# A change to a kernel

A Trainium2 kernel in raw Bass. Each change is traced through the code before it is run; then its result is given, and at the end why.

## The inputs

The reference program's inputs, by name, type and shape:

~~~text
x: float32 [32, 64, 256]
ctx_1024: float32 [32, 1601, 256]
L0_xattn_Wq: float32 [256, 256]
L0_xattn_bq: float32 [256]
L0_xattn_Wk: float32 [256, 256]
L0_xattn_bk: float32 [256]
L0_xattn_Wv: float32 [256, 256]
L0_xattn_bv: float32 [256]
L0_xattn_Wo: float32 [256, 256]
L0_xattn_bo: float32 [256]
L0_attn_Wq: float32 [256, 256]
L0_attn_Wk: float32 [256, 256]
L0_attn_Wv: float32 [256, 256]
L0_attn_Wo: float32 [256, 256]
L0_ffn_w_router: float32 [8, 256]
L0_ffn_w_gate: float32 [512, 256]
L0_ffn_w_down: float32 [8, 256, 512]
~~~

## The kernel

This version passes the check below. Parts that the changes do not touch are left out, as marked.

~~~python
from contextlib import ExitStack
import concourse.bass as bass
from concourse import mybir
F32 = mybir.dt.float32
F32R = mybir.dt.float32r
U32 = mybir.dt.uint32
ALU = mybir.AluOpType
ACT = mybir.ActivationFunctionType
AX = mybir.AxisListType
P = 128
B, TQ, C = 32, 64, 256
S = 1601
H, D = 16, 16
KC = C // P
HM = P // D
HB = HM // 2
HR = P // 2
TILES = -(-S // P)
TAIL_ROWS = S - (TILES - 1) * P
GROUP = 4
GROUPS = -(-TILES // GROUP)
SP = S + 1
VW = D + 1
PAIRS = H // 2
BP = B // 2
E, TOPK, HID = 8, 2, 512
CAPACITY = -(-(B * TQ) * 5 // (E * 4))
KH = HID // P
EPS = 1e-5
GATE_EPS = 1e-6
NEG = -1e30
SCALE = D ** -0.5
HALF_SCALE = D ** -0.25
V_USES = -(-TILES // 2)
A_USES = 8 * (GROUPS - 1) + 2
S0, S1, PV, T = ("S0",), ("S1",), ("PV",), ("T",)
D0, D1, D2 = (("D", n) for n in range(3))
def k_(g, m):
    return ("K", g, m)
def v_(u):
    return ("V", u)
def a_(g, j):
    return ("A", g, j)
SLOTS = [
# ... lines 45 to 52 left out
    [S0, a_(2, 3), D0, S1, a_(2, 4), D1, v_(5), PV, a_(2, 5), D2, T],
    [a_(2, 6), S0, S1, D0, k_(3, 0), a_(2, 7), D1, PV, k_(3, 1), D2, T],
    [S0, a_(3, 0), D0, S1, a_(3, 1), D1, v_(6), PV, D2, T],
    [S0, ("M", 0), D0, S1, ("M", 1), D1, PV, ("XT",), D2, T],
    [S0, D0, S1, PV, D1, ("Q",), D2, T],
]
YZ_ORDER = [it for slot in SLOTS for it in slot if it[0] in ("K", "A", "M", "XT", "Q")]
YZ = {it: n % 2 for n, it in enumerate(YZ_ORDER)}
assert len(YZ_ORDER) % 2 == 0
T_PE = ["o_turned", "on_turned", "cross_out", "ln2_turned", "qk", "v", "s0", "s1", "p_turned0",
        "p_turned1", "pv", "at_turned", "self_out", "ln3_turned", "router", "cumsum", "hidden",
        "down0", "down1", "down2", "down3"]
T_DVE = ["xbo", "rden", "on", "x1", "stat2", "aggr2", "eps2", "xn2", "xnT2", "s0", "s1", "smax", "pT0", "ssum", "srec", "at", "x2", "stat3",
         "aggr3", "eps3", "xn3", "xnT3", "lmax", "esum", "erec", "gates", "top8", "topi", "topf",
         "oh0", "oh1", "mask", "keep", "msum", "kept", "gk", "gsum", "geps", "grec", "comb",
         "den", "sig0", "sig1", "sig2", "sig3", "hid", "y0", "y1", "y2", "y3", "y4", "y5", "y6", "y7"]
T_ACT = ["onT0", "onT1", "qkT", "vb0", "vb1", "p", "pT1", "atT", "gexp", "hexp"]
T_POOL = ["rstd2", "kb00", "kb01", "kb10", "kb11", "ssub", "rstd3"]
T_SLOT = {n: k + (k > T_PE.index("s1")) + (k > T_PE.index("cumsum")) + (k > T_PE.index("hidden"))
          for k, n in enumerate(T_PE)}
PUT_OFF = {"xn2": ("cross_out", 1, 0), "p": ("s1", 2, 0), "ssum": ("p_turned0", 1, 0),
           "xn3": ("self_out", 1, 0), "gates": ("router", 1, 0), "sig0": ("hidden", 1, 0),
           "sig1": ("hidden", 1, 1), "sig2": ("hidden", 1, 2), "sig3": ("hidden", 2, 0),
           "hid": ("hidden", 2, 1)}
T_DRAIN = {
    "o_turned": ("dve", "on"), "on_turned": ("act", "onT1"), "cross_out": ("dve", "x1"),
    "ln2_turned": ("dve", "xnT2"), "qk": ("act", "qkT"), "v": ("act", "vb1"), "s0": ("dve", "s0"),
    "s1": ("dve", "s1"), "p_turned0": ("dve", "pT0"), "p_turned1": ("act", "pT1"),
    "pv": ("dve", "at"), "at_turned": ("act", "atT"), "self_out": ("dve", "x2"),
    "ln3_turned": ("dve", "xnT3"), "router": ("act", "gexp"), "cumsum": ("dve", "keep"),
    "hidden": ("dve", "hid"), "down0": ("dve", "y1"), "down1": ("dve", "y3"),
    "down2": ("dve", "y5"), "down3": ("dve", "y7"),
}
def rows_of(t):
    return P if t < TILES - 1 else TAIL_ROWS
def cols_of(g):
    return min(GROUP * P, SP - g * GROUP * P)
def build(nc, a, out):
    with ExitStack() as ctx:
        def sb(name, shape, dt=F32):
            return ctx.enter_context(nc.sbuf_tensor(name, shape, dt))
        def sem(name):
            return ctx.enter_context(nc.semaphore(name))
        ident = sb("ident", [P, P])
        ones = sb("ones", [P, P])
        tri = sb("tri", [P, P])
# ... lines 99 to 122 left out
        q_max = [sb(f"q_max{n}", [HR + 1, KC, 2, HB * TQ], F32R) for n in range(2)]
        v_sb = [sb(f"v_sb{n}", [P, TILES * H * VW + 2 * D]) for n in range(2)]
        probs = [sb(f"probs{n}", [P, H * TQ]) for n in range(2)]
        q_hi, q_lo = sb("q_hi", [P, KC, HB * TQ], F32R), sb("q_lo", [P, KC, HB * TQ], F32R)
# ... lines 127 to 134 left out
        o_sb = sb("o_sb", [P, 4, 2 * TQ])
        x_res = sb("x_res", [P, C])
        x_bo = x_res
        rden = sb("rden", [P, H])
        attended = sb("attended", [P, 2, C])
# ... lines 140 to 147 left out
        k_block = sb("k_block", [P, 2, KC, HB, TQ])
# ... lines 149 to 152 left out
        hexp = flat_block[:, 0:HID].rearrange("p (m t) -> p m t", t=P)
        hidden = flat_block[:, HID:2 * HID].rearrange("p (m t) -> p m t", t=P)
# ... lines 155 to 159 left out
        y_sb = xn
        s_ps = [ctx.enter_context(nc.psum_tensor(f"s_ps{n}", [P, 2, 512], F32)) for n in range(2)]
        o_ps = ctx.enter_context(nc.psum_tensor("o_ps", [P, 512], F32))
        x_ps = ctx.enter_context(nc.psum_tensor("x_ps", [P, 512], F32))
        yz_ps = [ctx.enter_context(nc.psum_tensor(f"yz_ps{n}", [P, 512], F32)) for n in range(2)]
# ... lines 165 to 170 left out
        res_in = sem("res_in")
        out_done = sem("out_done")
# ... lines 173 to 189 left out
        t_pe, t_dve, t_act, t_pool = sem("t_pe"), sem("t_dve"), sem("t_act"), sem("t_pool")
        def apart(eng):
            eng.sem_inc(wait_carrier, 1)
        def tail_wait(eng, who, name, p):
            s, names = {"pe": (t_pe, T_PE), "dve": (t_dve, T_DVE), "act": (t_act, T_ACT),
                        "pool": (t_pool, T_POOL)}[who]
            eng.wait_ge(s, p * len(names) + names.index(name) + 1)
        N_CONST, N_SPLIT, N_WEIGHTS, N_TAIL_WEIGHTS = 14, 7, 7, 8
        MOVES = 6 * 16
        block = ctx.enter_context(nc.Block())
        def run(eng, step, tail_only, begin):
            begin()
            step(eng, -2, 0, None, main=False, prep=False, qprep=True, tail=False)
            step(eng, -1, 1, None, main=False, prep=True, qprep=True, tail=False)
            step(eng, 0, 0, 0, main=True, prep=True, qprep=True, tail=False)
            step(eng, 1, 1, 0, main=True, prep=True, qprep=True, tail=False)
            with eng.Fori(1, BP - 1) as i:
                step(eng, i * 2, 0, i, main=True, prep=True, qprep=True, tail=True)
                step(eng, i * 2 + 1, 1, i, main=True, prep=True, qprep=True, tail=True)
            step(eng, B - 2, 0, BP - 1, main=True, prep=True, qprep=False, tail=True)
            step(eng, B - 1, 1, BP - 1, main=True, prep=False, qprep=False, tail=True)
            tail_only(BP - 1)
        def pieces():
            return [(t, it) for t in range(TILES) for it in SLOTS[t]]
        def tail_of_slot(c, t):
            return [n for n in T_PE if T_SLOT[n] == c * TILES + t]
        def put_off_to(c, t, j):
            return [n for n, (fill, late, k) in PUT_OFF.items()
                    if T_SLOT[fill] + late == c * TILES + t and k == j]
        def put_off_of(fill):
            return [n for n, (f, _, _) in PUT_OFF.items() if f == fill]
        xr = a["x"].rearrange("b t d -> (b t) d")
        outr = out.rearrange("b t d -> (b t) d")
        ctx_t = a["ctx_t"]
        @block.sync
        def _(sp):
            def begin():
                def load(dst, src):
                    sp.dma_start(dst, src).then_inc(weights_in, 16)
                sp.sem_inc(out_done, 16)
                load(wq[:], a["wq"].rearrange("(k p) n -> p k n", p=P))
                load(staged[0], a["wk"].rearrange("(k p) n -> p k n", p=P))
                load(staged[1], a["wv"].rearrange("(k p) n -> p k n", p=P))
                for dst, n in ((bq, "bq"), (bk, "bk"), (bv, "bv")):
                    load(dst[:], a[n])
                load(bo[:], a["bo"].partition_broadcast(P))
            def late_weights():
                for dst, n in ((wo, "wo"), (sq, "sq"), (sk, "sk"), (sv, "sv"), (so, "so"),
                               (w_router, "router"), (w_gate, "gate"), (w_down, "down")):
                    sp.dma_start(dst[:], a[n].rearrange("(k p) n -> p k n", p=P)).then_inc(tail_weights_in, 16)
            def step(sp, b, c, i, main, prep, qprep, tail):
                if qprep:
                    if main or prep:
                        sp.wait_ge(q_filled, b * 2 + 3)
                    sp.dma_start(xq[:], xr[bass.ds(b * TQ + 2 * TQ, TQ), :]).then_inc(xq_in, 16)
                if prep:
                    stack_q(sp, b + 1, 1 - c, main)
                    load_ctx(sp, b + 1, 3)
                    stack_k(sp, b + 1, 0, main)
                if qprep:
                    load_ctx(sp, b + 2, 0)
                if not main and prep:
                    late_weights()
                if prep:
                    stack_k(sp, b + 1, 1, main)
                if qprep:
                    load_ctx(sp, b + 2, 1)
                if tail and c == 1:
                    store(sp, i - 1)
                if main and c == 1:
                    load_res(sp, i)
                if prep:
                    stack_k(sp, b + 1, 2, main)
                if qprep:
                    load_ctx(sp, b + 2, 2)
                if prep:
                    stack_k(sp, b + 1, 3, main)
            def move(sp, dst, src, done):
                sp.dma_start(dst.bitcast(F32), src.bitcast(F32)).then_inc(done, 16)
            def stack_q(sp, b, c, main):
                sp.wait_ge(q_cut_step, b * 4 + 4)
                apart(sp)
                if main and not (isinstance(b, int) and b == 1):
                    sp.wait_ge(scores_ready, b * TILES - TILES)
                for hf in range(2):
                    rows = slice(hf * HR, (hf + 1) * HR)
                    move(sp, q_pair[c][0:HR, :, hf], q_hi[rows], q_in)
                    move(sp, q_pair[c][HR:P, :, hf], q_hi[rows], q_in)
                    move(sp, q_max[c][0:HR, :, hf], q_lo[rows], q_in)
            def stack_k(sp, b, gr, main):
                n = min(GROUP * P, S - gr * GROUP * P)
                cols = slice(gr * GROUP * P, gr * GROUP * P + n)
                sp.wait_ge(k_lo_made, b * 8 + gr * 2 + 2)
                apart(sp)
                if main:
                    sp.wait_ge(scores_ready, b * TILES - TILES + min(GROUP * gr + GROUP, TILES))
                for hf in range(2):
                    rows = slice(hf * HR, (hf + 1) * HR)
                    move(sp, k_pair[0:HR, :, hf, cols], k_hi[gr % 2][rows, :, 0:n], k_in[gr])
                    move(sp, k_pair[HR:P, :, hf, cols], k_lo[gr % 2][rows, :, 0:n], k_in[gr])
                    move(sp, k_one[0:HR, :, hf, cols], k_hi[gr % 2][rows, :, 0:n], k_in[gr])
            def load_ctx(sp, b, gr):
                if not (isinstance(b, int) and b == 0 and gr == 0):
                    sp.wait_ge(ctx_cut, b * GROUPS + gr)
                n = min(GROUP * P, S - gr * GROUP * P)
                sp.dma_start(ctx_raw[:, :, 0:n],
                             ctx_t[bass.ds(b * C, C), gr * GROUP * P:gr * GROUP * P + n]
                             .rearrange("(k p) s -> p k s", p=P)).then_inc(ctx_in, 16)
            def load_res(sp, p):
                sp.dma_start(x_res[:], xr[bass.ds(p * P, P), :]).then_inc(res_in, 16)
            def store(sp, p):
                tail_wait(sp, "dve", "y7", p)
                sp.dma_start(outr[bass.ds(p * P, P), :], y_sb[:]).then_inc(out_done, 16)
            def tail_only(p):
                store(sp, p)
                sp.wait_ge(out_done, 16 * BP + 16)
            staged = [hidden[:].rearrange("p (k x) n -> p k (x n)", k=KC),
                      hexp[:].rearrange("p (k x) n -> p k (x n)", k=KC)]
            run(sp, step, tail_only, begin)
        @block.gpsimd
        def _(pool):
            g = nc.gpsimd
            def begin():
                n = [0]
                def made(ins):
                    n[0] += 1
                    ins.then_inc(consts_ready, 1)
                    pool.wait_ge(consts_ready, n[0])
                made(g.memset(ones[:], 1.0))
                made(g.affine_select(out=ident[:], in_=ones[:], compare_op=ALU.is_equal, fill=0.0, base=0,
                                     pattern=[[-1, P]], channel_multiplier=1))
                made(g.affine_select(out=tri[:], in_=ones[:], compare_op=ALU.is_ge, fill=0.0, base=0,
                                     pattern=[[1, P]], channel_multiplier=-1))
                made(g.affine_select(out=head_mask[:], in_=ones[:, 0:HM], compare_op=ALU.is_ge, fill=0.0,
                                     base=0, pattern=[[-D, HM]], channel_multiplier=1))
                made(g.affine_select(out=head_mask[:], in_=head_mask[:], compare_op=ALU.is_ge, fill=0.0,
                                     base=D - 1, pattern=[[D, HM]], channel_multiplier=-1))
                made(g.tensor_tensor(block_mask[:], head_mask[:, 0:HB], head_mask[:, HB:HM], ALU.add))
                made(g.affine_select(out=half_mask[:], in_=ones[:, 0:2], compare_op=ALU.is_ge, fill=0.0,
                                     base=0, pattern=[[-TQ, 2]], channel_multiplier=1))
                made(g.affine_select(out=half_mask[:], in_=half_mask[:], compare_op=ALU.is_ge, fill=0.0,
                                     base=TQ - 1, pattern=[[TQ, 2]], channel_multiplier=-1))
                made(g.memset(causal[:], 0.0))
                for lo in (0, TQ):
                    made(g.affine_select(out=causal[lo:lo + TQ, :], in_=causal[lo:lo + TQ, :],
                                         compare_op=ALU.is_ge, fill=NEG, base=0, pattern=[[-1, TQ]],
                                         channel_multiplier=1))
                made(g.iota(iota8[:], pattern=[[1, E]], base=0, channel_multiplier=0,
                            allow_small_or_imprecise_dtypes=True))
                made(g.memset(neg_half[:], -0.5))
                made(g.memset(chosen_before[:], 0.0))
            def cut_q(b):
                v = b * 4
                pool.wait_ge(q_drained, b * 2 + 2)
                if not (isinstance(b, int) and b == 0):
                    pool.wait_ge(q_cut_step, v)
                    pool.wait_ge(q_in, b * MOVES)
                    pool.wait_ge(a_filled, b * A_USES)
                apart(pool)
                g.tensor_copy(qT_hi[:], qT[:]).then_inc(q_cut_step, 1)
                pool.wait_ge(q_cut_step, v + 1)
                spread(q_hi, qT_hi[:].bitcast(F32)).then_inc(q_cut_step, 1)
                g.tensor_tensor(qT_lo[:], qT[:], qT_hi[:].bitcast(F32), ALU.subtract).then_inc(q_cut_step, 1)
                pool.wait_ge(q_cut_step, v + 3)
                spread(q_lo, qT_lo[:]).then_inc(q_cut_step, 1)
            def spread(dst, src):
                shape = [P, KC, HB, TQ]
                mask = block_mask[:].unsqueeze(2).unsqueeze(1).to_broadcast(shape)
                return g.tensor_tensor(dst[:].rearrange("p k (h t) -> p k h t", t=TQ),
                                       src.unsqueeze(2).to_broadcast(shape), mask, ALU.mult)
            def cut_ctx(b, c, gr):
                n = cols_of(gr)
                pool.wait_ge(ctx_in, (b * GROUPS + gr + 1) * 16)
                if gr >= 2:
                    pool.wait_ge(v_filled, b * V_USES + 2 * gr - 2)
                elif not (isinstance(b, int) and b == 0):
                    pool.wait_ge(v_filled, b * V_USES - 1 + gr)
                src = ctx_raw[:, :, 0:n]
                hi, lo = ctx_hi[gr % 2][:, :, 0:n], ctx_lo[gr % 2][:, :, 0:n]
                apart(pool)
                g.tensor_copy(hi, src).then_inc(ctx_hi_made, 1)
                pool.wait_ge(ctx_hi_made, b * GROUPS + gr + 1)
                g.tensor_tensor(lo, src, hi.bitcast(F32), ALU.subtract).then_inc(ctx_cut, 1)
            def rstd(s, mv, p):
                g.tensor_tensor(mv[:, 3:4], mv[:, 2:3], neg_half[0:p, :], ALU.pow).then_inc(s, 1)
            def step(pool, b, c, i, main, prep, qprep, tail):
                if prep:
                    cut_q(b + 1)
                for t in range(TILES):
                    if prep and t in (3, 6):
                        cut_ctx(b + 1, 1 - c, t // 3 + 1)
                    if qprep and t in (9, 11):
                        cut_ctx(b + 2, c, (t - 9) // 2)
                    if qprep and t == 10:
                        pool.wait_ge(q_norm_step, b * 4 + 11)
                        rstd(q_rstd, xq_mv, TQ)
                    if tail:
                        for n in tail_of_slot(c, t):
                            tail_part(n, i - 1)
            def tail_part(n, p):
                if n in ("cross_out", "self_out"):
                    k = "2" if n == "cross_out" else "3"
                    tail_wait(pool, "dve", "eps" + k, p)
                    rstd(t_pool, t_mv, P)
                elif n == "qk":
                    tail_wait(pool, "act", "qkT", p)
                    shape = [P, HB, TQ]
                    for bb in range(2):
                        for m in range(KC):
                            src = sqkT[:, 1, m, bb * TQ:(bb + 1) * TQ]
                            g.tensor_tensor(k_block[:, bb, m], src.unsqueeze(1).to_broadcast(shape),
                                            block_mask[:].unsqueeze(2).to_broadcast(shape),
                                            ALU.mult).then_inc(t_pool, 1)
                elif n == "s1":
                    tail_wait(pool, "dve", "smax", p)
                    g.tensor_tensor(s_sb[:], s_sb[:], s_max[:].unsqueeze(2).to_broadcast([P, H, TQ]),
                                    ALU.subtract).then_inc(t_pool, 1)
            def tail_only(p):
                for n in T_PE:
                    tail_part(n, p)
            run(pool, step, tail_only, begin)
        @block.scalar
        def _(act):
            s = nc.scalar
            def begin():
                pass
            def exp_tile(b, c, t):
                par, r = (c + t) % 2, rows_of(t)
                act.wait_ge(scores_ready, b * TILES + t + 1)
                if not (isinstance(b, int) and b == 0 and t < 2):
                    act.wait_ge(pv_done, b * TILES + t - 1)
                s.activation(probs[par][0:r, :], s_ps[par][0:r].rearrange("p a n -> p (a n)"),
                             ACT.Exp).then_inc(probs_ready, 1)
            def k_part(b, gr, m):
                n = cols_of(gr)
                if m == 0:
                    if gr >= 2:
                        act.wait_ge(k_in[gr - 2], b * MOVES + MOVES)
                    elif not (isinstance(b, int) and b == 0):
                        act.wait_ge(k_in[gr + 2], b * MOVES)
                act.wait_ge(k_filled, b * 8 + gr * 2 + m + 1)
                s.activation(k_hi[gr % 2][:, m, 0:n],
                             yz_ps[YZ[("K", gr, m)]][:, 0:n], ACT.Identity,
                             bias=bk[:, m:m + 1]).then_inc(k_hi_made, 1)
            def max_part(b, c, m):
                act.wait_ge(max_turned, b * 2 + m + 1)
                s.activation(q_max[c][HR:HR + 1, m].rearrange("o h n -> o (h n)"),
                             yz_ps[YZ[("M", m)]][HR:HR + 1, :], ACT.Copy).then_inc(max_rows_made, 1)
            def v_part(b, c, u):
                act.wait_ge(v_filled, b * V_USES + u + 1)
                n = 2 if 2 * u + 1 < TILES else 1
                r = rows_of(2 * u)
                dst = v_sb[c][0:r, 2 * u * H * VW:(2 * u + n) * H * VW].rearrange("p (h d) -> p h d", d=VW)
                src = x_ps[0:r, 0:n * C].rearrange("p (h d) -> p h d", d=D)
                s.activation(dst[:, :, 0:D], src, ACT.Copy).then_inc(v_copied, 1)
            def tail_deferred(n, p):
                if n == "p":
                    tail_wait(act, "pool", "ssub", p)
                    s.activation(s_sb[:], s_sb[:], ACT.Exp).then_inc(t_act, 1)
            def tail_part(n, p):
                if n not in ("on_turned", "qk", "v", "p_turned1", "at_turned", "router", "hidden"):
                    return
                tail_wait(act, "pe", n, p)
                if n == "on_turned":
                    for k in range(KC):
                        s.activation(tT[:, k, :], x_ps[:, k * P:(k + 1) * P], ACT.Identity,
                                     bias=bv[:, k:k + 1]).then_inc(t_act, 1)
                elif n == "qk":
                    s.activation(sqkT[:].rearrange("p j k t -> p (j k t)"), x_ps[:], ACT.Copy,
                                 scale=HALF_SCALE).then_inc(t_act, 1)
                elif n == "v":
                    src = x_ps[:].rearrange("p (b q h d) -> p (b q) h d", b=2, q=PAIRS, h=2)
                    for h in range(2):
                        dst = v_block[:].rearrange("p b q h d -> p (b q) h d")
                        s.activation(dst[:, :, h, :], src[:, :, h, :], ACT.Copy,
                                     scale=half_mask[:, h:h + 1]).then_inc(t_act, 1)
                elif n == "p_turned1":
                    s.activation(pT[:, 4:8, :], x_ps[:].rearrange("p (q t) -> p q t", q=4),
                                 ACT.Copy).then_inc(t_act, 1)
                elif n == "at_turned":
                    s.activation(tT[:], x_ps[:, 0:KC * P].rearrange("p (k t) -> p k t", k=KC),
                                 ACT.Copy).then_inc(t_act, 1)
                elif n == "router":
                    tail_wait(act, "dve", "lmax", p)
                    s.activation(gate[:, 0, :], x_ps[:, 0:E], ACT.Exp, bias=gcol[:, 0:1]).then_inc(t_act, 1)
                elif n == "hidden":
                    s.activation(hexp[:].rearrange("p m t -> p (m t)"), x_ps[:], ACT.Exp,
                                 scale=-1.0).then_inc(t_act, 1)
            def step(act, b, c, i, main, prep, qprep, tail):
                if not main and not prep:
                    act.wait_ge(weights_in, 16 * N_WEIGHTS)
                    act.wait_ge(consts_ready, N_CONST)
                for t, it in pieces():
                    if it == S1 and main:
                        exp_tile(b, c, t)
                    elif it[0] == "K" and prep:
                        k_part(b + 1, it[1], it[2])
                    elif it[0] == "M" and prep:
                        max_part(b + 1, 1 - c, it[1])
                    elif it[0] == "V" and prep:
                        if it[1] == 0 and not main:
                            act.wait_ge(split_ready, N_SPLIT)
                        v_part(b + 1, 1 - c, it[1])
                    elif it[0] == "D" and tail:
                        for n in put_off_to(c, t, it[1]):
                            tail_deferred(n, i - 1)
                    elif it == T and tail:
                        for n in tail_of_slot(c, t):
                            tail_part(n, i - 1)
            def tail_only(p):
                for n in T_PE:
                    tail_part(n, p)
                    for d in put_off_of(n):
                        tail_deferred(d, p)
            run(act, step, tail_only, begin)
        @block.vector
        def _(dve):
            v = nc.vector
            def begin():
                n = [0]
                def made(ins):
                    n[0] += 1
                    ins.then_inc(split_ready, 1)
                    dve.wait_ge(split_ready, n[0])
                made(v.memset(v_sb[0][:], 1.0))
                made(v.memset(v_sb[1][:], 1.0))
                dve.wait_ge(consts_ready, N_CONST)
                made(v.memset(k_one[HR:HR + 1].bitcast(F32), 1.0))
                dve.wait_ge(weights_in, 16 * N_WEIGHTS)
                for src, hi, lo in ((hidden, wk_hi, wk_lo), (hexp, wv_hi, wv_lo)):
                    src = src[:].rearrange("p (k x) n -> p k (x n)", k=KC)
                    made(v.tensor_copy(hi[:], src))
                    made(v.tensor_tensor(lo[:], src, hi[:].bitcast(F32), ALU.subtract))
            def k_part(b, gr, m):
                n = cols_of(gr)
                dve.wait_ge(k_hi_made, b * 8 + gr * 2 + m + 1)
                v.scalar_tensor_tensor(out=k_lo[gr % 2][:, m, 0:n], in0=yz_ps[YZ[("K", gr, m)]][:, 0:n],
                                       scalar=bk[:, m:m + 1], in1=k_hi[gr % 2][:, m, 0:n].bitcast(F32),
                                       op0=ALU.add, op1=ALU.subtract).then_inc(k_lo_made, 1)
# ... lines 529 to 541 left out
            def max_part(b):
                dve.wait_ge(a_reduced, b * A_USES + A_USES)
                v.tensor_reduce(neg_max[:], maxima[:].rearrange("p g q -> p q g"), AX.X, ALU.max,
                                negate=True).then_inc(neg_max_made, 1)
            def norm_stats(b):
                dve.wait_ge(xq_in, b * 16 + 16)
                v.bn_stats(xq_stat[:], xq[:]).then_inc(q_norm_step, 1)
                dve.wait_ge(q_norm_step, b * 4 + 1)
                apart(dve)
                v.bn_aggr(xq_mv[:, 0:2], xq_stat[:]).then_inc(q_norm_step, 1)
                dve.wait_ge(q_norm_step, b * 4 + 2)
                v.tensor_scalar(xq_mv[:, 2:3], xq_mv[:, 1:2], EPS, None, ALU.add).then_inc(q_norm_step, 1)
            def norm_apply(b):
                dve.wait_ge(q_rstd, b + 1)
                v.tensor_scalar(xq[:], xq[:], xq_mv[:, 0:1], xq_mv[:, 3:4], ALU.subtract,
                                ALU.mult).then_inc(q_norm_step, 1)
            def xt_part(b):
                dve.wait_ge(q_filled, b * 2 + 1)
                v.tensor_copy(xqT[:].rearrange("p k t -> p (k t)"),
                              yz_ps[YZ[("XT",)]][:, 0:KC * TQ]).then_inc(q_drained, 1)
            def q_part(b):
                dve.wait_ge(q_filled, b * 2 + 2)
                if not (isinstance(b, int) and b == 0):
                    dve.wait_ge(q_cut_step, b * 4)
                for m in range(KC):
                    ins = v.tensor_scalar(qT[:, m, :], yz_ps[YZ[("Q",)]][:, m * TQ:(m + 1) * TQ],
                                          bq[:, m:m + 1], SCALE, ALU.add, ALU.mult)
                ins.then_inc(q_drained, 1)
            def copy_o(b, c, i):
                dve.wait_ge(pv_done, b * TILES + TILES)
                src = o_ps[:, 0:4 * TQ].rearrange("p (g t) -> p g t", g=4)
                v.tensor_copy(o_sb[:, :, c * TQ:(c + 1) * TQ], src).then_inc(o_copied, 1)
            def bcast(ap, shape, axis):
                return ap.unsqueeze(axis).to_broadcast(shape)
            def counted(p):
                def done(ins, name):
                    ins.then_inc(t_dve, 1)
                    tail_wait(dve, "dve", name, p)
                return done
            def tail_deferred(n, p):
                done = counted(p)
                if n in ("xn2", "xn3"):
                    k, x = n[2], (x1 if n == "xn2" else x2)
                    tail_wait(dve, "pool", "rstd" + k, p)
                    done(v.tensor_scalar(xn[:], x[:], t_mv[:, 0:1], t_mv[:, 3:4], ALU.subtract, ALU.mult),
                         "xn" + k)
                elif n == "ssum":
                    tail_wait(dve, "act", "p", p)
                    done(v.tensor_reduce(s_sum[:], s_sb[:], AX.X, ALU.add), "ssum")
                    done(v.reciprocal(s_rec[:], s_sum[:]), "srec")
                elif n == "gates":
                    tail_wait(dve, "act", "gexp", p)
                    done(v.tensor_reduce(gcol[:, 1:2], gate[:, 0, :], AX.X, ALU.add), "esum")
                    done(v.reciprocal(gcol[:, 2:3], gcol[:, 1:2]), "erec")
                    done(v.tensor_scalar(gate[:, 1, :], gate[:, 0, :], gcol[:, 2:3], None, ALU.mult), "gates")
                    apart(dve)
                    done(v.max(gate[:, 2, :], gate[:, 1, :]), "top8")
                    apart(dve)
                    done(v.max_index(top_i[:], gate[:, 2, :], gate[:, 1, :]), "topi")
                    done(v.tensor_copy(gate[:, 3, :], top_i[:]), "topf")
                    for k in range(TOPK):
                        done(v.tensor_scalar(gate[:, 4 + k, :], iota8[:], gate[:, 3, k:k + 1], None,
                                             ALU.is_equal), f"oh{k}")
                    done(v.tensor_tensor(gate[:, 6, :], gate[:, 4, :], gate[:, 5, :], ALU.add), "mask")
                elif n.startswith("sig"):
                    if n == "sig0":
                        tail_wait(dve, "act", "hexp", p)
                        done(v.tensor_scalar(hexp, hexp, 1.0, None, ALU.add), "den")
                    m = int(n[3])
                    done(v.reciprocal(hexp[:, m, :], hexp[:, m, :]), n)
                elif n == "hid":
                    done(v.tensor_tensor(hidden.rearrange("p m t -> p (m t)"), x_ps[:],
                                         hexp.rearrange("p m t -> p (m t)"), ALU.mult), n)
            def tail_part(n, p):
                done = counted(p)
                def norm(x, k):
                    done(v.bn_stats(t_stat[:], x[:]), "stat" + k)
                    apart(dve)
                    done(v.bn_aggr(t_mv[:, 0:2], t_stat[:]), "aggr" + k)
                    done(v.tensor_scalar(t_mv[:, 2:3], t_mv[:, 1:2], EPS, None, ALU.add), "eps" + k)
                if n not in ("on_turned", "qk", "v", "p_turned1", "at_turned", "hidden"):
                    tail_wait(dve, "pe", n, p)
                if n == "o_turned":
                    dve.wait_ge(res_in, p * 16 + 16)
                    done(v.tensor_tensor(x_bo[:], x_res[:], bo[:], ALU.add), "xbo")
                    o = x_ps[:].rearrange("p (h d) -> p h d", d=2 * D)
                    done(v.reciprocal(rden[:].unsqueeze(2), o[:, :, D:D + 1]), "rden")
                    done(v.tensor_tensor(on[:].rearrange("p (h d) -> p h d", d=D), o[:, :, 0:D],
                                         bcast(rden[:], [P, H, D], 2), ALU.mult), "on")
                elif n == "cross_out":
                    done(v.tensor_tensor(x1[:], x_ps[:, 0:C], x_bo[:], ALU.add), "x1")
                    dve.wait_ge(out_done, p * 16 + 16)
                    norm(x1, "2")
                elif n in ("ln2_turned", "ln3_turned"):
                    done(v.tensor_copy(xnT[:].rearrange("p k t -> p (k t)"), x_ps[:, 0:KC * P]),
                         "xnT" + n[2])
                elif n in ("s0", "s1"):
                    m = int(n[1])
                    done(v.tensor_tensor(s_sb[:, m * HM:(m + 1) * HM, :],
                                         x_ps[:].rearrange("p (h t) -> p h t", t=TQ),
                                         bcast(causal[:], [P, HM, TQ], 1), ALU.add), n)
                    if m == 1:
                        done(v.tensor_reduce(s_max[:], s_sb[:], AX.X, ALU.max), "smax")
                elif n == "p_turned0":
                    done(v.tensor_copy(pT[:, 0:4, :], x_ps[:].rearrange("p (q t) -> p q t", q=4)), "pT0")
                elif n == "pv":
                    done(v.tensor_tensor(on[:].rearrange("p (h d) -> p h d", d=D),
                                         x_ps[:, 0:C].rearrange("p (h d) -> p h d", d=D),
                                         bcast(s_rec[:], [P, H, D], 2), ALU.mult), "at")
                elif n == "self_out":
                    done(v.tensor_tensor(x2[:], x_ps[:, 0:C], x1[:], ALU.add), "x2")
                    norm(x2, "3")
                elif n == "router":
                    done(v.tensor_reduce(gcol[:, 0:1], x_ps[:, 0:E], AX.X, ALU.max, negate=True), "lmax")
                elif n == "cumsum":
                    done(v.tensor_scalar(gate[:, 7, :], x_ps[:, 0:E], float(CAPACITY), None, ALU.is_le),
                         "keep")
                    done(v.tensor_tensor(chosen_before[:], chosen_before[:], gate[:, 6, :], ALU.add), "msum")
                    done(v.tensor_tensor(gate[:, 8, :], gate[:, 6, :], gate[:, 7, :], ALU.mult), "kept")
                    done(v.tensor_tensor(gate[:, 9, :], gate[:, 8, :], gate[:, 1, :], ALU.mult), "gk")
                    done(v.tensor_reduce(gcol[:, 3:4], gate[:, 9, :], AX.X, ALU.add), "gsum")
                    done(v.tensor_scalar(gcol[:, 4:5], gcol[:, 3:4], GATE_EPS, None, ALU.add), "geps")
                    done(v.reciprocal(gcol[:, 5:6], gcol[:, 4:5]), "grec")
                    done(v.tensor_scalar(gate[:, 10, :], gate[:, 9, :], gcol[:, 5:6], None, ALU.mult), "comb")
                elif n.startswith("down"):
                    for k in range(2):
                        e = 2 * int(n[4]) + k
                        done(v.scalar_tensor_tensor(out=y_sb[:], in0=x_ps[:, k * C:(k + 1) * C],
                                                    scalar=gate[:, 10, e:e + 1],
                                                    in1=(x2 if e == 0 else y_sb)[:], op0=ALU.mult,
                                                    op1=ALU.add), f"y{e}")
            def step(dve, b, c, i, main, prep, qprep, tail):
                for t, it in pieces():
                    if it[0] == "K" and prep:
                        k_part(b + 1, it[1], it[2])
                    elif it[0] == "A" and prep:
                        a_part(b + 1, 1 - c, it[1], it[2])
                        if it == a_(GROUPS - 1, 1):
                            max_part(b + 1)
                    elif it == PV and qprep and t == 9:
                        norm_stats(b + 2)
                    elif it == PV and qprep and t == 10:
                        norm_apply(b + 2)
                    elif it[0] == "XT" and qprep:
                        xt_part(b + 2)
                    elif it[0] == "Q" and qprep:
                        q_part(b + 2)
                    elif it[0] == "D" and tail:
                        for n in put_off_to(c, t, it[1]):
                            tail_deferred(n, i - 1)
                    elif it == T and tail:
                        for n in tail_of_slot(c, t):
                            tail_part(n, i - 1)
                if main:
                    if c == 0 and not (isinstance(i, int) and i == 0):
                        tail_wait(dve, "pe", "o_turned", i - 1)
                    copy_o(b, c, i)
            def tail_only(p):
                for n in T_PE:
                    tail_part(n, p)
                    for d in put_off_of(n):
                        tail_deferred(d, p)
            run(dve, step, tail_only, begin)
        @block.tensor
        def _(pe):
            mm, tr = nc.tensor.matmul, nc.tensor.transpose
            last_x = [None]
            def x_free():
                if last_x[0] is not None:
                    last_x[0]()
# ... lines 712 to 725 left out
            def three(out_, wt_hi, wt_lo, mv_hi, mv_lo):
                n = 0
                for k in range(KC):
                    for w_, m_ in ((wt_hi, mv_hi), (wt_hi, mv_lo), (wt_lo, mv_hi)):
                        ins = mm(out_, w_[:, k], m_[:, k], start=(n == 0), stop=(n == 3 * KC - 1))
                        n += 1
                return ins
            def full(out_, w_, m_, chunks):
                for k in range(chunks):
                    ins = mm(out_, w_(k), m_(k), start=(k == 0), stop=(k == chunks - 1))
                return ins
            def k_part(b, gr, m):
                n, cols = cols_of(gr), slice(m * P, (m + 1) * P)
                if m == 0:
                    pe.wait_ge(ctx_cut, b * GROUPS + gr + 1)
                ch, cl = ctx_hi[gr % 2][:, :, 0:n], ctx_lo[gr % 2][:, :, 0:n]
                three(yz_ps[YZ[("K", gr, m)]][:, 0:n], wk_hi[:, :, cols], wk_lo[:, :, cols], ch,
                      cl).then_inc(k_filled, 1)
            def v_part(b, u):
                x_free()
                for t in range(2 * u, min(2 * u + 2, TILES)):
                    gr, r = t // GROUP, rows_of(t)
                    cols = slice((t % GROUP) * P, (t % GROUP) * P + r)
                    ins = three(x_ps[0:r, (t % 2) * C:(t % 2 + 1) * C], ctx_hi[gr % 2][:, :, cols],
                                ctx_lo[gr % 2][:, :, cols], wv_hi[:], wv_lo[:])
                ins.then_inc(v_filled, 1)
                last_x[0] = lambda: pe.wait_ge(v_copied, b * V_USES + u + 1)
# ... lines 753 to 767 left out
            def scores(b, c, t, m):
                par, r = (c + t) % 2, rows_of(t)
                if m == 0:
# ... lines 771 to 775 left out
                    if not (isinstance(b, int) and b == 0 and t < 2):
                        pe.wait_ge(probs_ready, b * TILES + t - 1)
                cols = slice(t * P, t * P + r)
                for hf in range(2):
# ... lines 780 to 784 left out
            def pv(b, c, t):
                par, r = (c + t) % 2, rows_of(t)
                pe.wait_ge(probs_ready, b * TILES + t + 1)
                if t == 0:
                    pe.wait_ge(v_copied, b * V_USES + V_USES)
# ... lines 790 to 800 left out
            def max_turn(b, m):
                pe.wait_ge(neg_max_made, b + 1)
                for j in range(4):
                    q = 4 * m + j
                    ins = mm(yz_ps[YZ[("M", m)]][HR:HR + 1, j * P:(j + 1) * P], neg_max[:, q:q + 1],
                             ident[:], start=True, stop=True)
                ins.then_inc(max_turned, 1)
            def xt_part(b):
                pe.wait_ge(q_norm_step, b * 4 + 4)
                apart(pe)
                for k in range(KC):
                    ins = tr(yz_ps[YZ[("XT",)]][:, k * TQ:(k + 1) * TQ], xq[:, k * P:(k + 1) * P],
                             ident[0:TQ, 0:TQ])
                ins.then_inc(q_filled, 1)
            def q_part(b):
                pe.wait_ge(q_drained, b * 2 + 1)
                for m in range(KC):
                    ins = full(yz_ps[YZ[("Q",)]][:, m * TQ:(m + 1) * TQ],
                               lambda k: wq[:, k, m * P:(m + 1) * P], lambda k: xqT[:, k, :], KC)
                ins.then_inc(q_filled, 1)
            def tail_part(n, p):
                def need(who, name):
                    tail_wait(pe, who, name, p)
                x_free()
                if n == "o_turned":
# ... lines 826 to 828 left out
                elif n in ("on_turned", "at_turned", "ln2_turned", "ln3_turned"):
                    need("dve", {"on": "on", "at": "at", "ln2": "xn2", "ln3": "xn3"}[n.split("_")[0]])
                    src = xn if n[0:2] == "ln" else on
                    for k in range(KC):
                        ins = tr(x_ps[:, k * P:(k + 1) * P], src[:, k * P:(k + 1) * P], ident[:])
                elif n in ("cross_out", "self_out"):
                    need("act", "onT1" if n == "cross_out" else "atT")
                    w = wo if n == "cross_out" else so
                    ins = full(x_ps[:, 0:C], lambda k: tT[:, k, :], lambda k: w[:, k, :], KC)
                elif n == "qk":
                    need("dve", "xnT2")
                    for j, w in enumerate((sq, sk)):
                        for m in range(KC):
                            ins = full(x_ps[:, (KC * j + m) * P:(KC * j + m + 1) * P],
                                       lambda k: w[:, k, m * P:(m + 1) * P], lambda k: xnT[:, k, :], KC)
                elif n == "v":
                    for bb in range(2):
                        for half in range(2):
                            ins = full(x_ps[half * TQ:(half + 1) * TQ, bb * C:(bb + 1) * C],
                                       lambda k: xnT[:, k, bb * TQ:(bb + 1) * TQ],
                                       lambda k: sv[:, k, :], KC)
                elif n in ("s0", "s1"):
                    m = int(n[1])
                    need("pool", "kb11")
                    apart(pe)
                    for hf in range(2):
# ... lines 855 to 860 left out
                        if hf == 0:
                            ins.then_inc(first_half_done, 1)
                            pe.wait_ge(first_half_done, p * 2 + m + 1)
                            apart(pe)
                elif n in ("p_turned0", "p_turned1"):
                    need("act", "p")
                    flat = s_sb[:].rearrange("p h t -> p (h t)")
                    for j in range(4):
                        q = 4 * int(n[-1]) + j
                        ins = tr(x_ps[:, j * P:(j + 1) * P], flat[:, q * P:(q + 1) * P], ident[:])
                elif n == "pv":
                    need("act", "pT1")
                    for bb in range(2):
                        for q in range(PAIRS):
                            ins = mm(x_ps[bb * TQ:(bb + 1) * TQ, q * 2 * D:(q + 1) * 2 * D],
                                     pT[:, q, bb * TQ:(bb + 1) * TQ], v_block[:, bb, q].rearrange("p h d -> p (h d)"),
                                     start=True, stop=True)
                elif n == "router":
                    need("dve", "xnT3")
                    ins = full(x_ps[:, 0:E], lambda k: xnT[:, k, :], lambda k: w_router[:, k, :], KC)
                elif n == "cumsum":
                    need("dve", "mask")
                    mm(x_ps[:, 0:E], tri[:], gate[:, 6, :], start=True, stop=False)
                    ins = mm(x_ps[:, 0:E], ones[:], chosen_before[:], start=False, stop=True)
                elif n == "hidden":
                    for m in range(KH):
                        ins = full(x_ps[:, m * P:(m + 1) * P], lambda k: w_gate[:, k, m * P:(m + 1) * P],
                                   lambda k: xnT[:, k, :], KC)
                elif n.startswith("down"):
                    need("dve", "hid")
                    j = int(n[4])
                    ins = full(x_ps[:], lambda k: hidden[:, k, :],
                               lambda k: w_down[:, k, j * 512:(j + 1) * 512], KH)
                ins.then_inc(t_pe, 1)
                last_x[0] = lambda: tail_wait(pe, *T_DRAIN[n], p)
            def begin():
                pe.wait_ge(consts_ready, N_CONST)
                pe.wait_ge(split_ready, N_SPLIT)
                pe.wait_ge(weights_in, 16 * N_WEIGHTS)
            def step(pe, b, c, i, main, prep, qprep, tail):
                if main and c == 0:
                    last_x[0] = lambda: pe.wait_ge(v_copied, b * V_USES + V_USES)
                    if isinstance(b, int) and b == 0:
                        pe.wait_ge(tail_weights_in, 16 * N_TAIL_WEIGHTS)
                for t, it in pieces():
                    if it in (S0, S1) and main:
                        scores(b, c, t, (S0, S1).index(it))
                    elif it[0] == "V" and prep:
                        v_part(b + 1, it[1])
                    elif it[0] == "K" and prep:
                        yz_free(it, b)
                        k_part(b + 1, it[1], it[2])
                    elif it[0] == "A" and prep:
                        yz_free(it, b)
                        a_part(b + 1, it[1], it[2])
                    elif it[0] == "M" and prep:
                        yz_free(it, b)
                        max_turn(b + 1, it[1])
                    elif it[0] == "XT" and qprep:
                        yz_free(it, b)
                        xt_part(b + 2)
                    elif it[0] == "Q" and qprep:
                        yz_free(it, b)
                        q_part(b + 2)
                    elif it == PV and main and t:
                        pv(b, c, t - 1)
                    elif it == T and tail:
                        for n in tail_of_slot(c, t):
                            tail_part(n, i - 1)
                if main:
                    pv(b, c, TILES - 1)
            def tail_only(p):
                for n in T_PE:
                    tail_part(n, p)
            run(pe, step, tail_only, begin)
def kernel(**inputs):
# ... lines 937 to 939 left out
    def turned(w):
        return np.ascontiguousarray(np.swapaxes(w, -1, -2))
    def columns(v):
        return np.ascontiguousarray(v.reshape(KC, P).T)
# ... lines 944 to 957 left out
    aps = {n: nc.dram_tensor(f"in_{n}", v.shape, F32, kind="ExternalInput").ap() for n, v in arrays.items()}
    out = nc.dram_tensor("out", (B, TQ, C), F32, kind="ExternalOutput").ap()
# ... lines 960 to 963 left out
~~~

## The check

Each version is built for the chip and then run in the instruction-level simulator with its race detector on. The run must end, and the outputs must be finite and agree with the reference within bounds. A version can fail by a data race, a semaphore race, a deadlock, NaN or inf, wrong values, a read of memory that it has not written, or a refusal by the build. The simulator fills memory that was never written with NaN and refuses most reads of bytes that still belong to an earlier tile.

## Change 1, to the kernel above

~~~diff
--- before.py
+++ after.py
@@ -65,22 +65,22 @@
 T_DVE = ["xbo", "rden", "on", "x1", "stat2", "aggr2", "eps2", "xn2", "xnT2", "s0", "s1", "smax", "pT0", "ssum", "srec", "at", "x2", "stat3",
          "aggr3", "eps3", "xn3", "xnT3", "lmax", "esum", "erec", "gates", "top8", "topi", "topf",
          "oh0", "oh1", "mask", "keep", "msum", "kept", "gk", "gsum", "geps", "grec", "comb",
-         "den", "sig0", "sig1", "sig2", "sig3", "hid", "y0", "y1", "y2", "y3", "y4", "y5", "y6", "y7"]
-T_ACT = ["onT0", "onT1", "qkT", "vb0", "vb1", "p", "pT1", "atT", "gexp", "hexp"]
-T_POOL = ["rstd2", "kb00", "kb01", "kb10", "kb11", "ssub", "rstd3"]
-T_SLOT = {n: k + (k > T_PE.index("s1")) + (k > T_PE.index("cumsum")) + (k > T_PE.index("hidden"))
+         "den", "sig0", "sig1", "sig2", "sig3", "y0", "y1", "y2", "y3", "y4", "y5", "y6", "y7"]
+T_ACT = ["onT0", "onT1", "qkT", "vb0", "vb1", "p", "pT1", "atT", "gexp", "hexp", "hcopy"]
+T_POOL = ["rstd2", "kb00", "kb01", "kb10", "kb11", "ssub", "rstd3", "hid"]
+T_SLOT = {n: k + (k > T_PE.index("s1")) + (k > T_PE.index("cumsum")) + 2 * (k > T_PE.index("hidden"))
           for k, n in enumerate(T_PE)}
-PUT_OFF = {"xn2": ("cross_out", 1, 0), "p": ("s1", 2, 0), "ssum": ("p_turned0", 1, 0),
+PUT_OFF = {"xn2": ("cross_out", 1, 0), "p": ("s1", 2, 1), "ssum": ("p_turned0", 1, 0),
            "xn3": ("self_out", 1, 0), "gates": ("router", 1, 0), "sig0": ("hidden", 1, 0),
            "sig1": ("hidden", 1, 1), "sig2": ("hidden", 1, 2), "sig3": ("hidden", 2, 0),
-           "hid": ("hidden", 2, 1)}
+           "hid": ("hidden", 2, 2)}
 T_DRAIN = {
     "o_turned": ("dve", "on"), "on_turned": ("act", "onT1"), "cross_out": ("dve", "x1"),
     "ln2_turned": ("dve", "xnT2"), "qk": ("act", "qkT"), "v": ("act", "vb1"), "s0": ("dve", "s0"),
     "s1": ("dve", "s1"), "p_turned0": ("dve", "pT0"), "p_turned1": ("act", "pT1"),
     "pv": ("dve", "at"), "at_turned": ("act", "atT"), "self_out": ("dve", "x2"),
     "ln3_turned": ("dve", "xnT3"), "router": ("act", "gexp"), "cumsum": ("dve", "keep"),
-    "hidden": ("dve", "hid"), "down0": ("dve", "y1"), "down1": ("dve", "y3"),
+    "hidden": ("act", "hcopy"), "down0": ("dve", "y1"), "down1": ("dve", "y3"),
     "down2": ("dve", "y5"), "down3": ("dve", "y7"),
 }
 def rows_of(t):
@@ -254,10 +254,6 @@
                     stack_k(sp, b + 1, 1, main)
                 if qprep:
                     load_ctx(sp, b + 2, 1)
-                if tail and c == 1:
-                    store(sp, i - 1)
-                if main and c == 1:
-                    load_res(sp, i)
                 if prep:
                     stack_k(sp, b + 1, 2, main)
                 if qprep:
@@ -295,13 +291,7 @@
                 sp.dma_start(ctx_raw[:, :, 0:n],
                              ctx_t[bass.ds(b * C, C), gr * GROUP * P:gr * GROUP * P + n]
                              .rearrange("(k p) s -> p k s", p=P)).then_inc(ctx_in, 16)
-            def load_res(sp, p):
-                sp.dma_start(x_res[:], xr[bass.ds(p * P, P), :]).then_inc(res_in, 16)
-            def store(sp, p):
-                tail_wait(sp, "dve", "y7", p)
-                sp.dma_start(outr[bass.ds(p * P, P), :], y_sb[:]).then_inc(out_done, 16)
             def tail_only(p):
-                store(sp, p)
                 sp.wait_ge(out_done, 16 * BP + 16)
             staged = [hidden[:].rearrange("p (k x) n -> p k (x n)", k=KC),
                       hexp[:].rearrange("p (k x) n -> p k (x n)", k=KC)]
@@ -384,8 +374,15 @@
                         pool.wait_ge(q_norm_step, b * 4 + 11)
                         rstd(q_rstd, xq_mv, TQ)
                     if tail:
+                        for j in range(3):
+                            for n in put_off_to(c, t, j):
+                                tail_deferred(n, i - 1)
                         for n in tail_of_slot(c, t):
                             tail_part(n, i - 1)
+            def tail_deferred(n, p):
+                if n == "hid":
+                    tail_wait(pool, "dve", "sig3", p)
+                    g.tensor_tensor(hidden, hidden, hexp, ALU.mult).then_inc(t_pool, 1)
             def tail_part(n, p):
                 if n in ("cross_out", "self_out"):
                     k = "2" if n == "cross_out" else "3"
@@ -407,12 +404,19 @@
             def tail_only(p):
                 for n in T_PE:
                     tail_part(n, p)
+                    for d in put_off_of(n):
+                        tail_deferred(d, p)
             run(pool, step, tail_only, begin)
         @block.scalar
         def _(act):
             s = nc.scalar
             def begin():
                 pass
+            def load_res(act, p):
+                act.dma_start(x_res[:], xr[bass.ds(p * P, P), :]).then_inc(res_in, 16)
+            def store(act, p):
+                tail_wait(act, "dve", "y7", p)
+                act.dma_start(outr[bass.ds(p * P, P), :], y_sb[:]).then_inc(out_done, 16)
             def exp_tile(b, c, t):
                 par, r = (c + t) % 2, rows_of(t)
                 act.wait_ge(scores_ready, b * TILES + t + 1)
@@ -475,6 +479,8 @@
                 elif n == "hidden":
                     s.activation(hexp[:].rearrange("p m t -> p (m t)"), x_ps[:], ACT.Exp,
                                  scale=-1.0).then_inc(t_act, 1)
+                    s.activation(hidden[:].rearrange("p m t -> p (m t)"), x_ps[:],
+                                 ACT.Copy).then_inc(t_act, 1)
             def step(act, b, c, i, main, prep, qprep, tail):
                 if not main and not prep:
                     act.wait_ge(weights_in, 16 * N_WEIGHTS)
@@ -490,6 +496,10 @@
                         if it[1] == 0 and not main:
                             act.wait_ge(split_ready, N_SPLIT)
                         v_part(b + 1, 1 - c, it[1])
+                    elif it == T and t == TILES - 1 and c == 1 and main:
+                        if tail:
+                            store(act, i - 1)
+                        load_res(act, i)
                     elif it[0] == "D" and tail:
                         for n in put_off_to(c, t, it[1]):
                             tail_deferred(n, i - 1)
@@ -501,6 +511,7 @@
                     tail_part(n, p)
                     for d in put_off_of(n):
                         tail_deferred(d, p)
+                store(act, p)
             run(act, step, tail_only, begin)
         @block.vector
         def _(dve):
@@ -609,9 +620,6 @@
                         done(v.tensor_scalar(hexp, hexp, 1.0, None, ALU.add), "den")
                     m = int(n[3])
                     done(v.reciprocal(hexp[:, m, :], hexp[:, m, :]), n)
-                elif n == "hid":
-                    done(v.tensor_tensor(hidden.rearrange("p m t -> p (m t)"), x_ps[:],
-                                         hexp.rearrange("p m t -> p (m t)"), ALU.mult), n)
             def tail_part(n, p):
                 done = counted(p)
                 def norm(x, k):
@@ -887,7 +895,7 @@
                         ins = full(x_ps[:, m * P:(m + 1) * P], lambda k: w_gate[:, k, m * P:(m + 1) * P],
                                    lambda k: xnT[:, k, :], KC)
                 elif n.startswith("down"):
-                    need("dve", "hid")
+                    need("pool", "hid")
                     j = int(n[4])
                     ins = full(x_ps[:], lambda k: hidden[:, k, :],
                                lambda k: w_down[:, k, j * 512:(j + 1) * 512], KH)
~~~

### Trace

1. Hunks in order.
- Tables: `hid` leaves T_DVE (54 names to 53) and joins T_POOL (7 to 8). `hcopy` joins T_ACT (10 to 11). The `down` slots shift by one, `p` moves to D1, `hid` moves to k=2, and the drain of `hidden` becomes `("act","hcopy")`.
- SP: `store` and `load_res` leave (`x_res`, `y_sb`, `res_in`, `out_done`).
- Pool: new `tail_deferred` computing `hidden *= hexp` (SBUF, `t_pool`).
- ACT: gains `load_res` and `store`, a second activation from `x_ps` to `hidden` (`t_act`), a branch at T of t=12, c=1, and a final store.
- DVE: the `hid` product goes.
- PE: `down*` waits for pool `hid`.

2. Slots. TILES = 13, so two steps give slots 0..25. New T_SLOT: s1 7, p_turned0 9, p_turned1 10, router 15, cumsum 16, hidden 18, down0..3 at 21..24. All are below 26, and slot 25 holds no PE piece. So does the new ACT branch at T, t=12, c=1 swallow a tail piece? `tail_of_slot(1, 12)` asks for slot 25 and gets an empty list, so nothing is lost.

3. Semaphore counts. T_ACT order per pair is onT0, onT1, qkT, vb0, vb1, p, pT1, atT, gexp, hexp, hcopy. In `hidden` the ACT code issues Exp and then Copy, which match positions 10 and 11. T_POOL gets rstd2, four kb, ssub, rstd3, hid, and issue order agrees: self_out in slot 13, hid in slot 20. T_DVE emits sig3 and then y0, with no `hid` in between. `tail_wait` uses `len(names)`, so p=0 gives 11 for hcopy and p=15 gives 176. The counts close.

4. Does the later `p` stall anything? `p` is now in slot 9 at D1, before T of slot 9, where PE turns it with `need("act", "p")`. `ssum` comes in slot 10. ssub comes from pool in slot 7. ACT still issues p after vb1 (slot 5) and before pT1 (slot 10). No cycle.

5. Can the moved store hang or tear? ACT waits for y7 at slot 25. DVE makes y7 at T of slot 24, after PE's down3 in the same slot. ACT's own slot-25 exp comes before T, so PE is not held by this wait. `out_done` starts at 16 from `sp.sem_inc`. DVE's cross_out waits `p * 16 + 16`: 16 for p=0, 32 for p=1 after store(0), 256 for p=15 after store(14). The final `tail_only` store brings 272, which SP awaits as `16 * BP + 16`. At most one store is in flight, since y7 of p comes after that wait.

6. `load_res(act, i)` writes `x_res`, which is also `x_bo`. For i=0 no earlier reader exists. For i≥1 the preceding store waited for y7 of i-1, and DVE had counted x1 of i-1 long before. The next reader waits `res_in` at `p * 16 + 16`. In the last step i=15 loads row block 15 for `tail_only(15)`. Both DMAs are SBUF/DRAM transfers issued from ACT, which the Trainium skill's DMA page lists as an HWDGE issuer. This part closes.

7. Operand legality. Pool reads `hidden` and `hexp`, both views of `flat_block`, whose definition is in the left-out lines. `hexp` and `hidden` were already operands of ACT, DVE and PE, and SP DMAs into both through `staged`. DMA cannot reach PSUM by the skill's PSUM page, so they are SBUF and legal for Pool. `x_ps` is read only by ACT here. Its next writer on PE waits for hcopy through T_DRAIN, covering both ACT reads since hcopy is the later.

8. Overwrites of `hidden` by hcopy: ACT waits `tail_wait(act, "pe", "hidden", p)`, and PE's matmuls finish in order, so down3 of p-1 and anything PE read earlier is over. `hexp` of p-1 was read by Pool's hid, for which PE's down0 of p-1 waited. Both directions close.

9. Who orders Pool's read of `hidden` after the write by hcopy? Pool does `tail_wait(pool, "dve", "sig3", p)` and then `g.tensor_tensor(hidden, hidden, hexp, ALU.mult)`. DVE's sig chain starts with `tail_wait(dve, "act", "hexp", p)`, a wait on t_act ≥ p*11+10. hcopy is increment p*11+11. The chain therefore covers the Exp and the reciprocals, but names nothing after the Exp. FIFO issue on ACT orders Exp before Copy, which is the wrong direction for this need: completion of Exp says nothing about completion of Copy.

10. Could some other wait supply the edge in a middle trip? hcopy is issued in slot 18 (c=1, t=5) and sig3 in slot 20. DVE's `k_part` waits on `k_hi_made`, incremented by later ACT work, so a K item in slots t=6..7 would close it while prep is true. Those SLOTS rows are left out. That path may close in the loop.

11. The last pair has no such help. `tail_only(15)` is printed entirely for Pool, DVE and ACT. For n="hidden", DVE's `tail_part` matches no branch and has no PE wait. Deferred sig0 waits t_act ≥ 15*11+10 = 175; den and sig0..sig3 wait only on t_dve. Pool reaches hid with only earlier waits (rstd3 after eps3) plus sig3. t_act = 176 is awaited by PE alone, in `x_free` before down0, and PE signals nothing to Pool or DVE between `hidden` and that point. DVE's earlier `copy_o` precedes the tail. So nothing orders ACT's Copy into `hidden` before Pool's read and write of the same bytes.

12. Would the same values come out? DVE performs den on 512 columns and four reciprocals, each with a semaphore wait, after Exp. ACT's Copy of 512 columns starts right behind Exp and would normally land first. Wrong numbers are thus unlikely; that is timing, not ordering. The final step (b=31, prep=False) shows the same lack: with no K or A work, DVE takes no later ACT wait between slots 18 and 20.

13. Deadlock check for hid: Pool waits in slot 20 for sig3, whose ancestors are ACT's Exp and PE's hidden. Pool's cuts at t=3 and t=6 are already issued, and those at t=9 and 11 come later. down0 in slot 21 needs hid. No cycle appears.

14. Weighing: stores, loads, counts and slots hold. The unordered pair is ACT hcopy against Pool hid on `hidden`, structural on every schedule of the last tail and perhaps also in the step before. The forecast is that the race detector reports it, with values otherwise likely right.

Verdict before the run: it fails with a data race (chance of passing: 7 in 100).

### Result

The version failed with a data race.

~~~text
RaceCondition: Single-core race (core 0)
READ(k_block) without proper synchronization with prior op WRITE(k_block) which is Activation instruction #1147, but this READ is only synchronized with Activation instructions through #1146.
Prior Instruction I-1619 : ACT Activation out=[dt.float32@k_block_set+512:[[1024, 128], [1, 512]]] in=[dt.float32@x_ps_set:[[512, 128], [1, 512]], 0, 1, 0] func=ActivationFunctionType.Copy  update:S[t_act]++1
Current Instruction I-919 :  PL TensorTensor wait:S[t_dve]>=787 out=[dt.float32@k_block_set+512:[[1024, 128], [1, 512]]] in=[dt.float32@k_block_set+512:[[1024, 128], [1, 512]], dt.float32@k_block_set:[[1024, 128], [1, 512]]] op=AluOpType.mult  update:S[t_pool]++1
~~~

## Trying a fix

Steps 9 and 12 found it. Activation #1147 (I-1619) is `hcopy`; #1146 is the Exp. Pool's I-919 is `hid`, whose `t_dve` wait of 787 = 14*53+45 is `sig3` of pair 14, in step b=31. The fix tried here: Pool itself waits for `hcopy`, in both callers.

~~~diff
--- before.py
+++ after.py
@@ -382,4 +382,5 @@
             def tail_deferred(n, p):
                 if n == "hid":
+                    tail_wait(pool, "act", "hcopy", p)
                     tail_wait(pool, "dve", "sig3", p)
                     g.tensor_tensor(hidden, hidden, hexp, ALU.mult).then_inc(t_pool, 1)
~~~

The wait asks for `t_act` at p*11+11, exactly the Copy's increment, so Pool's read and write of `hidden` follow it on every path. ACT issues the Copy in slot 18 and Pool waits in slot 20, so no cycle forms, and no count changes. Two waits before one instruction already occur in `exp_tile`. The remaining risk is a second fault hidden behind this race, in the moved DMAs or left-out lines. Chance of passing: 88 in 100.

The patched version passed the check.

The run confirms that the added wait removes the reported race and that no second fault shows; the patched version was not run on a chip. It cures the fault: Pool's multiply now follows the Copy that writes `hidden`. Nothing of the change is given up, and both callers are covered by the one line. The run did not test the moved store and load alone.

## Why change 1 failed

The rule comes from the message and the code: a wait covers only increments up to its value, so a chain that starts at the count of `hexp` does not cover the `hcopy` that ACT issues after it.

Before the change DVE itself formed `hid` from `x_ps` and wrote `hidden`, so within a pair's tail no second engine wrote those bytes between PE's `hidden` and `down0`.

The Trainium skill's architecture overview calls unsynchronized access to the same memory by independent engines a real hazard, so a chip is exposed too. The Copy would likely land first there, since Pool's read comes only after DVE's reciprocal chain (not run).

The trace in hindsight. Step 9 decided it, and steps 11 and 12 showed where no other wait helps. Step 11 built its proof on p = 15 in `tail_only`, while the reported pair is p = 14 in the step with b = 31, which step 12 named and step 14 kept as "perhaps". The result settles that doubt: the race is already present there. Pool issues the `hid` of each earlier pair before the reported one, and the run reported none of them. Whether K waits cover them, as step 10 supposed, cannot be read from the printed code, since those SLOTS rows are left out. The patched version differs by the one wait only, and its pass agrees with the trace's closing of the slots, the counts, and the moved store and load. The race for p = 15 would be met later and was not reported.

To carry over. When one engine's result is split into two writes with separate counts, check that each consumer's wait chain reaches the count of the last write it reads, or another signal ordered after that write, and check the unrolled last step and tail, where loop-only waits are gone.
